# A change to a kernel

A Trainium2 kernel in raw Bass. Each change is traced through the code before it is run; then its result is given, and at the end why.

## The inputs

From the reference program:

~~~python
kernel_name = 'mk_pixart_resid_d1_seqx_r8_bc4d80'
~~~

The reference program's inputs, by name, type and shape:

~~~text
x: float32 [16, 128, 128]
ctx_1024: float32 [16, 128, 128]
cond_1024: float32 [16, 128]
L0_xcond_fusion_W: float32 [128, 256]
L0_xcond_fusion_b: float32 [128]
L0_xcond_ln_gamma: float32 [128]
L0_xcond_ln_beta: float32 [128]
L0_ffn_Wq: float32 [128, 128]
L0_ffn_bq: float32 [128]
L0_ffn_Wk: float32 [128, 128]
L0_ffn_bk: float32 [128]
L0_ffn_Wv: float32 [128, 128]
L0_ffn_bv: float32 [128]
L0_ffn_Wo: float32 [128, 128]
L0_ffn_bo: float32 [128]
L0_ffn_router_w: float32 [128, 1]
L0_ffn_router_b: float32 [1]
L0_ffn_W1: float32 [4, 128, 512]
L0_ffn_b1: float32 [4, 512]
L0_ffn_W2: float32 [4, 512, 128]
L0_ffn_b2: float32 [4, 128]
L0_ffn_ln1_g: float32 [128]
L0_ffn_ln1_b: float32 [128]
L0_ffn_ln2_g: float32 [128]
L0_ffn_ln2_b: float32 [128]
~~~

## The kernel

This version passes the check below. Parts that the changes do not touch are left out, as marked.

~~~python
from contextlib import ExitStack
import concourse.bass as bass
from concourse import mybir
F32 = mybir.dt.float32
BF16 = mybir.dt.bfloat16
F32R = mybir.dt.float32r
I32 = mybir.dt.int32
U32 = mybir.dt.uint32
ALU = mybir.AluOpType
ACT = mybir.ActivationFunctionType
AX = mybir.AxisListType
P = 128
CHUNK = 512
TPC = CHUNK // P
LAYERS = 4
NHEAD = 16
HD = P // NHEAD
NE = 4
DFF = 512
FC = DFF // P
EPS = 1e-5
# ... lines 22 to 29 stand in the diff
PAIRS = STEPS // 2
def build(nc, x, ctx_w, cond, fusion_w, fusion_b, ln_gamma, ln_beta, wq, bq, wk, bk, wv, bv, wo, bo,
          router_w, router_b, w1, b1, w2, b2, ln1_g, ln1_b, ln2_g, ln2_b, out):
    B, S, D = x.shape
    NT = B
    NG = NT // TPC
    assert (S, D) == (P, P) and NT % TPC == 0
    SCALE = float(HD) ** -0.5
    with ExitStack() as stack:
        def sb(name, shape, dt=F32):
            return stack.enter_context(nc.sbuf_tensor(name, shape, dt))
        def sem(name):
            return stack.enter_context(nc.semaphore(name))
        bank = [stack.enter_context(nc.psum_tensor(f"bank{i}", [P, 512], F32)) for i in range(8)]
        x_rows = sb("x_rows", [P, NT, P])
        ident = sb("ident", [P, P])
        rw_s = sb("rw_s", [P, 1])
        ident_bf = sb("ident_bf", [P, P], BF16)
        head_mask = sb("head_mask", [P, NHEAD])
# ... lines 49 to 51 left out
        ctx_rows = sb("ctx_rows", [P, LAYERS, P])
        gate_wT = sb("gate_wT", [P, LAYERS, P + 1])
        gate_cur = sb("gate_cur", [P, P + 1])
        fw_rows = sb("fw_rows", [P, 2, P])
        fwT = sb("fwT", [P, 2, P])
        vec_rows = sb("vec_rows", [NVEC, P])
        vec = sb("vec", [P, NVEC])
        wq_s, wk_s, wv_s, wo_s = (sb(n, [P, P]) for n in ("wq_s", "wk_s", "wv_s", "wo_s"))
# ... lines 60 to 66 stand in the diff
        z_buf, t_buf = z_and_t[:, 0], z_and_t[:, 1]
        a_buf = [sb("a_fwd", [P, 2, TPC, P]), sb("a_bwd", [P, 2, TPC, P])]
        with nc.sbuf_tensor("work", [P, NHEAD, CHUNK], F32) as work:
            pass
        q_m = sb("q_m", [P, NHEAD, CHUNK], F32R)
# ... lines 72 to 77 left out
        fus = sb("fus", [P, CHUNK])
        x1 = fus[:, :].rearrange("p (t c) -> p t c", c=P)
        xn = sb("xn", [P, TPC, P])
        xnb = sb("xnb", [P, TPC, P])
# ... lines 82 to 93 stand in the diff
        probs = sb("probs", [P, 2, NHEAD, P])
        diag = [h[d][:, 0:CHUNK].bitcast(BF16).rearrange("p (i q) -> p i q", q=P) for d in range(2)]
        def diag_of(j):
            return diag[j // 2][:, 4 * (j % 2):4 * (j % 2) + 4, :]
        w1_in = probs[:, 0, :, :].rearrange("p (e a) q -> p e (a q)", e=NE)
        sums = sb("sums", [P, P])
        att = sb("att", [P, CHUNK])
# ... lines 101 to 108 left out
        mask = sb("mask", [P, TPC, NE])
        maskT = fw_rows[0:TPC * NE, 0, :]
# ... lines 111 to 113 left out
        o_s = ctx_rows
        names = """x_in0 x_in1 x_in2 x_in3 ctx_in vec_in fw_in rw_in attw_in bc_in b2_in w1_in w1_split w2_in out_done
        ident_done ones_done pool_init mask_done x_norm x_rowsT x_cols prep_T prep_cols
# ... lines 117 to 123 stand in the diff
        def col(r):
            return vec[:, r:r + 1]
        def tiles(ap):
            return ap.rearrange("p (t c) -> p t c", c=P)
        def chunk_of(k):
            c = (k % STEPS) // 2
            return slice(c * CHUNK, (c + 1) * CHUNK)
        class Chain:
            def __init__(self, eng, sm, base=0):
                self.eng, self.sm, self.base, self.n = eng, sm, base, 0
            def mark(self, ins):
                ins.then_inc(self.sm, 1)
                self.n += 1
            def then(self, ins):
                self.mark(ins)
# ... lines 139 to 142 left out
        def token_stats(dve, ch, src, slot, first=0, between=None):
            for i in range(TPC):
                last = dve.bn_stats(st[:, slot, first + i, :], src(i))
                if i == TPC - 1:
                    ch.mark(last)
                if between:
                    between()
        class Coefficients:
            LINKS = 12
            def __init__(self, dve, ch, slot, n, at=0):
                self.dve, self.ch, self.i = dve, ch, at
# ... lines 154 to 167 left out
            def link(self, i):
# ... lines 169 to 180 left out
                if i == 2:
                    return dve.scalar_tensor_tensor(out=v, in0=m2, scalar=1.0 / P, in1=w,
                                                    op0=ALU.mult, op1=ALU.add)
                if i == 3:
                    return dve.tensor_scalar(w.bitcast(U32), v.bitcast(U32), 1, None, ALU.logical_shift_right)
                if i == 4:
                    return dve.tensor_scalar(y.bitcast(I32), w.bitcast(I32), -1.0, RSQRT_MAGIC,
                                             ALU.mult, ALU.add)
                if i < 11:
                    step, j = divmod(i - 5, 3)
                    half, one_and_half = RSQRT_STEPS[step]
                    if j == 0:
                        return dve.scalar_tensor_tensor(out=w, in0=y, scalar=-half, in1=y,
                                                        op0=ALU.mult, op1=ALU.mult)
                    if j == 1:
                        return dve.tensor_tensor(w, w, v, ALU.mult)
                    return dve.scalar_tensor_tensor(out=self.rstd if step else y, in0=w, scalar=one_and_half,
                                                    in1=y, op0=ALU.add, op1=ALU.mult)
                return dve.scalar_tensor_tensor(out=self.nmr, in0=msum, scalar=-0.5, in1=self.rstd,
                                                op0=ALU.mult, op1=ALU.mult)
        def normalise(dve, dst, src, slot, first=0, between=None):
            for i in range(TPC):
                last = dve.tensor_scalar(dst(i), src(i), co[:, slot, 0, first + i:first + i + 1],
                                         co[:, slot, 1, first + i:first + i + 1], ALU.mult, ALU.add)
# ... lines 205 to 212 left out
            return bank[6 + k % 2]
        block = stack.enter_context(nc.Block())
        @block.sync
# ... lines 216 to 222 stand in the diff
                    sp.dma_start(x_rows[:, 0:TPC, :], xr[:, 0:TPC, :]).then_inc(x_in[0], 16)
                    sp.dma_start(ctx_rows[:, :, :], ctx_w[0:LAYERS].rearrange("l h i -> h l i")).then_inc(s["ctx_in"], 16)
                sp.dma_start(vec_rows[r:r + v2.shape[0], :], v2).then_inc(s["vec_in"], 16)
                r += v2.shape[0]
            for c in range(1, NG):
                sp.dma_start(x_rows[:, TPC * c:TPC * (c + 1), :], xr[:, TPC * c:TPC * (c + 1), :]).then_inc(x_in[c], 16)
# ... lines 229 to 235 stand in the diff
            for t in range(TPC):
                sp.dma_start(b2_blk[NE * t:NE * t + NE, t, :], b2).then_inc(s["b2_in"], 16)
            sp.dma_start(w1_in, w1.rearrange("e d f -> d e f")).then_inc(s["w1_in"], 16)
            for e in range(NE):
                sp.dma_start(w2_s[:, e, :, :], w2[e].rearrange("(c f) d -> f c d", f=P)).then_inc(s["w2_in"], 16)
# ... lines 241 to 244 left out
            for i in range(2):
                sp.wait_ge(s["o_r"], NG + i)
                at = (NG - 1) * TPC + 2 * i
                sp.dma_start(out_v[:, at:at + 2, :], o_s[:, 2 * i:2 * i + 2, :]).then_inc(s["out_done"], 16)
            sp.wait_ge(s["out_done"], 16 * (NG + 1))
        @block.gpsimd
        def _(pool):
            pool.memset(ident[:, :], 0.0).then_inc(s["ident_done"], 1)
            pool.memset(ident_bf[:, :], 0.0).then_inc(s["ident_done"], 1)
            pool.wait_ge(s["ident_done"], 2)
            for m in (ident[:, :], ident_bf[:, :]):
                pool.affine_select(out=m, in_=m, compare_op=ALU.not_equal, fill=1.0, base=0,
                                   pattern=[[-1, P]], channel_multiplier=1).then_inc(s["ident_done"], 1)
            pool.memset(ones_bf[:, :], 1.0).then_inc(s["ones_done"], 1)
            pool.memset(b2_blk[:, :, :], 0.0).then_inc(s["pool_init"], 1)
            for d in range(2):
# ... lines 261 to 267 stand in the diff
                wait(pool, "s_ready", n - 2)
                pool.tensor_tensor(b_buf[:, i, :], z_buf[:, i, :], t_buf[:, i, :],
                                   ALU.mult).then_inc(s["decay"], dirs)
                for d in ((k % 2,) if dirs == 1 else (0, 1)):
                    keep = slice(1, P) if d == 0 else slice(0, P - 1)
                    pool.tensor_scalar(a_buf[d][:, (k // 2) % 2, :, keep], tiles(z_buf[:, i, :])[:, :, keep],
                                       -1.0, 1.0, ALU.mult, ALU.add).then_inc(s["decay"], 1)
            for k in range(0, STEPS, 2):
                decay(0, k, dirs=2)
# ... lines 277 to 288 stand in the diff
            for e in range(NE):
# ... lines 290 to 296 stand in the diff
                pool.tensor_tensor(xnb[:, :, :], xn[:, :, :], bo_bc[:, :].unsqueeze(1).to_broadcast([P, TPC, P]),
                                   ALU.add).then_inc(s["xnb_r"], 1)
            def add_expert(g, e):
                pool.wait_ge(s["ym_r"], NE * g + e + 1)
                if e == 1:
                    pool.wait_ge(s["acc0_r"], g + 1)
                else:
                    pool.wait_ge(s["acc_r"], (NE - 1) * g + e - 1)
                pool.tensor_tensor(acc[:, :, :], acc[:, :, :], ym[:, e % 2, :, :],
                                   ALU.add).then_inc(s["acc_r"], 1)
            def finish(g, last=False):
                pool.wait_ge(s["x1_r"], g + 1)
                pool.tensor_tensor(x1b[:, :, :], x_rows[:, bass.ds(g * TPC, TPC), :],
                                   b2ln_bc[:, :].unsqueeze(1).to_broadcast([P, TPC, P]),
                                   ALU.add).then_inc(s["fin_pool"], 1)
# ... lines 312 to 315 left out
                pool.tensor_tensor(o_s[:, :, :], xh2[:, :, :], g2_bc[:, :].unsqueeze(1).to_broadcast([P, TPC, P]),
                                   ALU.mult).then_inc(s["fin_pool"], 1)
                pool.wait_ge(s["fin_pool"], 2 * g + 2)
                pool.tensor_tensor(o_s[:, :, :], o_s[:, :, :], x1b[:, :, :], ALU.add).then_inc(s["o_r"], 1)
            def spread_shift(g, t):
                for j in range(4):
                    pool.wait_ge(s["mneg_r"], NHEAD * g + 4 * t + j + 1)
                    wait(pool, "st_p", NHEAD * g + 4 * t + j - 3)
                    pool.tensor_tensor(diag_of(j), ident_bf[:, :].unsqueeze(1).to_broadcast([P, 4, P]),
                                       mneg[:, t % 2, 4 * j:4 * j + 4].unsqueeze(2).to_broadcast([P, 4, P]),
                                       ALU.mult).then_inc(s["diag_r"], 1)
# ... lines 327 to 345 left out
            for e in range(1, NE - 1):
# ... lines 347 to 349 left out
        def _(pe):
            def turn(dst, src, n=P):
                return pe.transpose(dst, src, ident[0:n, 0:n])
            pe.wait_ge(s["ident_done"], 4)
            pe.wait_ge(s["ctx_in"], 16)
# ... lines 355 to 361 stand in the diff
                for t in range(TPC):
                    last = turn(rows_bank(c)[:, t * P:(t + 1) * P], n_buf[:, c, t, :])
                last.then_inc(s["x_rowsT"], 1)
# ... lines 365 to 378 left out
            def to_rows(l, k):
# ... lines 380 to 384 left out
                src = h[k % 2][:, chunk_of(k)]
                for t in range(TPC):
                    dst = rows_bank(k)[:, t * P:(t + 1) * P]
                    pe.matmul(dst, s_buf[:, k % 4, t * P:(t + 1) * P], ident[:, :], is_transpose=True,
                              start=True, stop=False)
                    last = pe.matmul(dst, src[:, t * P:(t + 1) * P], ident[:, :], is_transpose=True,
# ... lines 391 to 401 left out
            pe.wait_ge(s["pool_init"], 3)
# ... lines 403 to 448 left out
            def stack_keys(g):
# ... lines 450 to 452 left out
                wait(pe, "mx_r", NHEAD * g)
                wait(pe, "exp_r", NHEAD * g)
# ... lines 455 to 478 left out
            def score_for_max(g, t, j):
# ... lines 480 to 482 left out
                wait(pe, "mx_r", NHEAD * g + 4 * t + j - 1)
# ... lines 484 to 486 left out
                last.then_inc(s["sc_p"], 1)
            def shifted_scores(g, t, between=None):
                for j in range(4):
                    wait(pe, "exp_r", NHEAD * g + 4 * t + j - 1)
                    dst = bank[2 + j % 2]
                    k_t, q_t = k_st[:, j, t * P:(t + 1) * P], q_m[:, 4 * j:4 * j + 4, t * P:(t + 1) * P]
                    pe.matmul(dst[:, :], k_t, q_t, start=True, stop=False, skip_group_check=True)
                    pe.wait_ge(s["diag_r"], NHEAD * g + 4 * t + j + 1)
                    last = pe.matmul(dst[:, :], ones_bf[:, :], diag_of(j), start=False, stop=True, skip_group_check=True)
                    last.then_inc(s["st_p"], 1)
# ... lines 497 to 502 left out
            def weighted_values(g, t, moe):
                pe.wait_ge(s["exp_r"], NHEAD * g + 4 * t + 4)
                if t == 0:
                    pe.wait_ge(s["v_r"], g + 1)
                    if moe:
                        pe.wait_ge(s["acc0_r"], g)
# ... lines 509 to 518 stand in the diff
                for t in range(TPC):
                    last = pe.matmul(bank[4][:, t * P:(t + 1) * P], att[:, t * P:(t + 1) * P], wo_s[:, :],
                                     start=True, stop=True)
                last.then_inc(s["wo_p"], 1)
            def back_to_cols(g, moe):
                pe.wait_ge(s["xh1_r"], g + 1)
                if moe:
                    pe.wait_ge(s["relu_r"], NE * FC * g)
                for t in range(TPC):
                    last = turn(bank[6][:, t * P:(t + 1) * P], xh[:, t, :])
                last.then_inc(s["xh1T_p"], 1)
            def router(g, more):
                pe.wait_ge(s["xaT_s"], g + 1)
                for t in range(TPC):
                    pe.matmul(bank[4][:, t * P:(t + 1) * P], xaT[:, t * P:(t + 1) * P], ident[:, :],
# ... lines 534 to 536 left out
                wait(pe, "ym_r", NE * g)
# ... lines 538 to 540 left out
                last.then_inc(s["key_p"], 1)
            def turn_mask(g):
                pe.wait_ge(s["mask_r"], g + 1)
                turn(bank[5][0:TPC * NE, 0:P], mask[:, :, :].rearrange("p t e -> p (t e)")).then_inc(s["maskT_p"], 1)
# ... lines 545 to 548 left out
            def hidden(g, e, behind=(), flip=0, pieces=range(FC)):
                for c in pieces:
# ... lines 551 to 553 left out
                    wait(pe, "relu_r", NE * FC * g + FC * e + c - 1)
                    at, dst = slice(c * P, (c + 1) * P), bank[6 + (c + flip) % 2]
                    pe.matmul(dst[:, :], w1_hi[:, e, at], xa_hi[:, :], start=True, stop=False)
                    pe.matmul(dst[:, :], w1_lo[:, e, at], xa_hi[:, :], start=False, stop=False)
                    if e == 0 and c == 0:
                        pe.wait_ge(s["xa_lo_r"], g + 1)
                    pe.matmul(dst[:, :], w1_hi[:, e, at], xa_lo[:, :], start=False, stop=True).then_inc(s["hid_p"], 1)
            def expert_out(g, e, t, dst=bank[5], final=False):
                if t == 0:
                    pe.wait_ge(s["relu_r"], NE * FC * g + FC * (e + 1))
                    if dst is not bank[5]:
                        pe.wait_ge(s["mx_r"], NHEAD * NG)
                    elif e:
                        pe.wait_ge(s["ym_r"], NE * g + e)
# ... lines 568 to 577 left out
            def group(g, moe=True, more=True):
# ... lines 579 to 585 left out
                if more:
                    if moe:
                        pe.wait_ge(s["relu_r"], NE * FC * m + 2 * FC)
# ... lines 589 to 619 left out
                elif moe:
                    expert(m, 2)
                    pe.wait_ge(s["relu_r"], NE * FC * g)
# ... lines 623 to 628 left out
                hidden(g, 0, (("xa_hi_r", g + 1), ("v_r", g + 2)) if more else (("xa_hi_r", g + 1), ("xa_hi_r", g + 1)),
# ... lines 630 to 646 left out
            to_rows(LAYERS - 1, STEPS - 3)
            pe.wait_ge(s["h_ready"], (LAYERS - 1) * STEPS + 2)
            pe.wait_ge(s["gated"], LAYERS * STEPS)
            fusion(0, bank[0])
            to_cols(LAYERS - 1, STEPS - 6)
            to_cols(LAYERS - 1, STEPS - 5)
            to_rows(LAYERS - 1, STEPS - 2)
            turn_fusion(0, bank[1])
            to_rows(LAYERS - 1, STEPS - 1)
            to_cols(LAYERS - 1, STEPS - 4)
            to_cols(LAYERS - 1, STEPS - 3)
            turn_xn(0, bank[0])
            pe.wait_ge(s["attw_in"], 64)
            queries_keys(0, bank[0], bank[1])
            window(LAYERS - 1, PAIRS + 2, gates=False)
            pe.wait_ge(s["ones_done"], 1)
# ... lines 663 to 673 stand in the diff
                group(g)
            group(NG - 1, more=False)
            hidden(NG - 1, 2)
# ... lines 677 to 682 left out
        def _(act):
            act.wait_ge(s["ident_done"], 4)
            act.activation(key[:, :], ident[:, 0:TPC], ACT.Sigmoid)
            act.wait_ge(s["prep_T"], 1)
            act.activation(gate_wT[:, :, 0:P], tiles(bank[0][:, :]), ACT.Identity).then_inc(s["prep_cols"], 1)
            act.wait_ge(s["prep_T"], 2)
            act.activation(vec[:, :], bank[1][:, 0:NVEC], ACT.Identity)
            act.activation(gate_wT[:, :, P], bank[1][:, R_COND:R_COND + LAYERS], ACT.Identity).then_inc(s["prep_cols"], 1)
            act.wait_ge(s["prep_cols"], 2)
            def x_cols(c):
                act.wait_ge(s["x_rowsT"], c + 1)
                act.activation(xT[:, c * CHUNK:(c + 1) * CHUNK], rows_bank(c)[:, :], ACT.Identity).then_inc(s["x_cols"], 1)
            def gates(l, k, layer0=False):
# ... lines 696 to 699 left out
                src = u_bank(k, layer0)[:, :]
                bias = gate_wT[:, 0, P:P + 1] if layer0 else gate_cur[:, P:P + 1]
                act.activation(z_buf[:, i, :], src, ACT.Sigmoid, bias=bias)
                act.activation(t_buf[:, i, :], src, ACT.Tanh, bias=bias).then_inc(s["gated"], dirs)
            def norm(l, k):
# ... lines 705 to 708 left out
                for t in range(TPC):
                    last = act.activation(n_buf[:, k % 4, t, :], rows_bank(k)[:, t * P:(t + 1) * P], ACT.Identity,
                                          scale=co[:, slot, 0, TPC + t:TPC + t + 1],
                                          bias=co[:, slot, 1, TPC + t:TPC + t + 1])
                last.then_inc(s["n_act"], 1)
            def affine(l, k):
                wait(act, "cols_ready", l * STEPS + k + 1)
                act.activation(h[k % 2][:, chunk_of(k)], cols_bank(k)[:, :], ACT.Identity,
                               scale=col(R_GAMMA), bias=col(R_BETA)).then_inc(s["h_ready"], 1)
# ... lines 718 to 728 left out
            for j in range(PAIRS):
# ... lines 730 to 732 left out
                if j == 1:
                    act.wait_ge(s["prep_T"], 3)
                    act.activation(fwT[:, :, :], bank[6][:, 0:2 * P].rearrange("p (a h) -> p a h", a=2),
                                   ACT.Identity).then_inc(s["prep_cols"], 1)
            with act.Fori(1, LAYERS) as l:
                act.wait_ge(s["u_ready"], l * STEPS)
                act.wait_ge(s["gated"], l * STEPS)
                act.activation(gate_cur[:, :], gate_wT[:, bass.ds(l, 1), :].rearrange("p o c -> p (o c)"),
                               ACT.Identity).then_inc(s["w_cur"], 1)
# ... lines 742 to 744 left out
            def fusion(g, src=bank[6]):
                act.wait_ge(s["fus_p"], g + 1)
                act.activation(fus[:, :], src[:, :], ACT.Identity, bias=col(R_FB)).then_inc(s["fus_s"], 1)
            def xn_cols(g, src=bank[6]):
                act.wait_ge(s["xnT_p"], g + 1)
                act.activation(xnT[:, :], src[:, :], ACT.Identity).then_inc(s["xnT_s"], 1)
            def queries_keys(g, q_bank=bank[6], k_bank=bank[7]):
                act.wait_ge(s["k_p"], g + 1)
                act.activation(k_hi[:, :], k_bank[:, :], ACT.Identity, bias=col(R_BK)).then_inc(s["k_hi_r"], 1)
                act.wait_ge(s["q_p"], g + 1)
                act.activation(q_hi[:, :], q_bank[:, :], ACT.Identity, bias=col(R_BQ)).then_inc(s["q_hi_r"], 1)
            def key_stacks(g):
                for j in (0, 2):
                    act.wait_ge(s["ks_p"], 4 * g + j + 1)
                    act.activation(k_st[:, j, :], bank[j][:, :], ACT.Identity).then_inc(s["ks_act"], 1)
            def query_heads(g, n):
                j = QUADS_ACT[not isinstance(g, int) or g > 0][n]
                act.wait_ge(s["qs_p"], 4 * g + j + 1)
                for i in range(4):
                    last = act.activation(q_m[:, 4 * j + i, :], bank[j][:, :], ACT.Identity, scale=quad_mask[:, i:i + 1])
                last.then_inc(s["qm_act"], 1)
            def exps(g, t, between=None):
                wait(act, "pv_p", TPC * g + t - 1)
                for j in range(4):
                    act.wait_ge(s["st_p"], NHEAD * g + 4 * t + j + 1)
                    act.activation(probs[:, t % 2, 4 * j:4 * j + 4, :], tiles(bank[2 + j % 2][:, :]), ACT.Exp,
                                   scale=SCALE).then_inc(s["exp_r"], 1)
                    if between and j >= 1:
# ... lines 773 to 782 stand in the diff
                    act.activation(dst[:, :], bank[6][:, :], ACT.Identity, scale=col(R_G1),
                                   bias=col(R_B1LN)).then_inc(s[done], 1)
            def relu(g, e, flip=0, pieces=range(FC)):
                for c in pieces:
                    act.wait_ge(s["hid_p"], NE * FC * g + FC * e + c + 1)
                    act.activation(hid[:, e % 2, c, :], bank[6 + (c + flip) % 2][:, :], ACT.Relu,
                                   bias=col(R_B1 + FC * e + c)).then_inc(s["relu_r"], 1)
            def mask_rows(g):
                act.wait_ge(s["maskT_p"], g + 1)
                act.activation(maskT[:, :], bank[5][0:TPC * NE, 0:P], ACT.Identity).then_inc(s["maskT_s"], 1)
            def group(g, moe=True, more=True):
                m = g - 1
                if more:
# ... lines 796 to 815 stand in the diff
                        relu(m, 3, pieces=range(2))
                    query_heads(g + 1, 1)
                    if moe:
# ... lines 819 to 824 left out
            norm(LAYERS - 1, STEPS - 5)
            fusion(0, bank[0])
            affine(LAYERS - 1, STEPS - 6)
            affine(LAYERS - 1, STEPS - 5)
            window(LAYERS - 1, PAIRS + 1, gated=False)
            norm(LAYERS - 1, STEPS - 1)
            xn_cols(0, bank[0])
            queries_keys(0, bank[0], bank[1])
# ... lines 833 to 838 stand in the diff
            query_heads(0, 0)
            query_heads(0, 1)
            group(0, moe=False)
# ... lines 842 to 844 left out
            for e in range(1, NE):
                relu(NG - 1, e)
        @block.vector
        def _(dve):
# ... lines 849 to 851 left out
            def x_stats(chunks):
                for i, c in enumerate(chunks):
# ... lines 854 to 856 left out
            def x_norm(chunks, links):
                ch.then(links.finish())
                for i, c in enumerate(chunks):
# ... lines 860 to 864 left out
            dve.reduce_sum(head_mask[:, :], ident[:, :].rearrange("p (h y) -> p h y", y=HD),
# ... lines 866 to 869 left out
            for blocks, n, value in ((sel_k[:, :, 0:2, :], 2, 0.0), (sel_k[:, :, 4:6, :], 2, 0.0), (sel_k[:, :, 2:4, :], 2, 1.0),
                                     (sel_q[:, :, 0::2, :], 3, 0.0), (sel_q[:, :, 1::2, :], 2, 1.0)):
                eye = ident[:, :].rearrange("p (j c) -> p j c", c=32).unsqueeze(2).to_broadcast([P, 4, n, 32])
                last = dve.tensor_scalar(blocks, eye, value, None, ALU.mult)
            last.then_inc(s["mask_done"], 1)
            dve.wait_ge(s["pool_init"], 5)
# ... lines 876 to 881 left out
            def scan(ch, l, k, clipped, layer0=False):
# ... lines 883 to 889 left out
                dve.tensor_tensor_scan(out_s, a, b, 0.0, ALU.mult, ALU.add).then_inc(s["s_ready"], 1)
# ... lines 891 to 951 left out
            class Norm:
# ... lines 953 to 960 left out
                def finish(self, ch, dst, name):
                    ch.then(self.co.finish())
                    normalise(dve, dst, self.src, 2).then_inc(s[name], 1)
            def front_rows(ch, g, fused=bank[7]):
                dve.wait_ge(s["fusT_p"], g + 1)
                x_g = x_rows[:, bass.ds(g * TPC, TPC), :]
                ch.then(dve.tensor_tensor(x1[:, :, :], tiles(fused[:, :]), x_g, ALU.add))
# ... lines 968 to 973 left out
            ch = Chain(dve, s["dve1"], before + (LAYERS - 1) * PER_LAYER)
            window(ch, LAYERS - 1, PAIRS, scans=False)
            front = front_rows(ch, 0, fused=bank[1])
            window(ch, LAYERS - 1, PAIRS + 1, scans=False, side=front, before_norm=lambda: finish_front(ch, 0, front))
            def low_parts(g, q_bank=bank[6], k_bank=bank[7]):
                for lo, hi, src, bias, ready, done in ((k_lo, k_hi, k_bank, R_BK, "k_hi_r", "k_lo_r"),
                                                       (q_lo, q_hi, q_bank, R_BQ, "q_hi_r", "q_lo_r")):
                    dve.wait_ge(s[ready], g + 1)
                    dve.scalar_tensor_tensor(out=lo[:, :], in0=src[:, :], scalar=col(bias), in1=hi[:, :].bitcast(F32),
                                             op0=ALU.add, op1=ALU.subtract).then_inc(s[done], 1)
# ... lines 984 to 987 left out
            def query_heads(g):
                for j in QUADS_DVE[not isinstance(g, int) or g > 0]:
                    dve.wait_ge(s["qs_p"], 4 * g + j + 1)
                    for i in range(4):
                        last = dve.tensor_scalar(q_m[:, 4 * j + i, :], bank[j][:, :], quad_mask[:, i:i + 1], None,
                                                 ALU.mult)
# ... lines 994 to 1004 stand in the diff
                    at = slice(4 * j, 4 * j + 4)
                    dve.wait_ge(s["mx_r"], NHEAD * g + 4 * t + j + 1)
                    dve.tensor_scalar(mneg[:, t % 2, at], mx[:, t % 2, at], -1.0, None, ALU.mult).then_inc(s["mneg_r"], 1)
                for j in range(4):
                    dve.wait_ge(s["sc_p"], NHEAD * g + 4 * t + j + 1)
                    dve.reduce_max(mx[:, t % 2, 4 * j:4 * j + 4], tiles(bank[j % 2][:, :]),
                                   AX.X).then_inc(s["mx_r"], 1)
                    between()
                    if j == 0:
                        wait(dve, "diag_r", NHEAD * g + 4 * t - 4)
                    else:
# ... lines 1016 to 1030 stand in the diff
                dve.wait_ge(s["xnb_r"], g + 1)
                dve.tensor_tensor(r1[:, :, :], tiles(bank[4][:, :]), xnb[:, :, :], ALU.add).then_inc(s["r1_r"], 1)
                dve.wait_ge(s["r1_r"], g + 1)
                return Norm(ch, lambda i: r1[:, i, :])
            def floor(ch, dst, src, flag):
                ch.then(dve.tensor_copy(ki[:, :], src))
                ch.then(dve.tensor_copy(dst, ki[:, :]))
                ch.then(dve.tensor_tensor(flag, dst, src, ALU.is_gt))
                ch.then(dve.tensor_tensor(dst, dst, flag, ALU.subtract))
            def xa_low(g):
                dve.wait_ge(s["xa_hi_r"], g + 1)
                dve.tensor_tensor(xa_lo[:, :], xaT[:, :], xa_hi[:, :].bitcast(F32), ALU.subtract).then_inc(s["xa_lo_r"], 1)
            def route(ch, g):
                dve.wait_ge(s["key_p"], g + 1)
                ch.then(dve.tensor_scalar(key[:, :], bank[5][:, 0:TPC], rb_bc[:, :], None, ALU.add))
                fl, quarter, fq, flag = (kf[:, i, :] for i in range(4))
                floor(ch, fl, key[:, :], flag)
                ch.then(dve.tensor_scalar(quarter, fl, 1.0 / NE, None, ALU.mult))
                floor(ch, fq, quarter, flag)
                ch.then(dve.scalar_tensor_tensor(out=fl, in0=fq, scalar=-float(NE), in1=fl, op0=ALU.mult, op1=ALU.add))
                wait(dve, "maskT_p", g)
                for e in range(NE):
                    last = dve.tensor_scalar(mask[:, :, e], fl, float(e), None, ALU.is_equal)
                last.then_inc(s["mask_r"], 1)
            def masked(g, e, src=bank[5]):
                dve.wait_ge(s["y_p"], NE * g + e + 1)
                if e == 3:
                    dve.wait_ge(s["acc_r"], 3 * g + 1)
                dve.tensor_tensor(ym[:, e % 2, :, :], tiles(src[:, :]),
                                  mask[:, :, e:e + 1].to_broadcast([P, TPC, P]), ALU.mult).then_inc(s["ym_r"], 1)
            def first_expert(g):
                masked(g, 0)
                dve.wait_ge(s["b2_p"], g + 1)
                dve.wait_ge(s["ym_r"], NE * g + 1)
                dve.tensor_tensor(acc[:, :, :], ym[:, 0, :, :], tiles(bank[4][:, :]), ALU.add).then_inc(s["acc0_r"], 1)
# ... lines 1066 to 1068 left out
            def finish_second(ch, g, norm):
                wait(dve, "o_r", g)
                dve.wait_ge(s["xh1T_p"], min(g + 2, NG) if isinstance(g, int) else g + 2)
                norm.finish(ch, lambda i: xh2[:, i, :], "xh2_r")
            def group(ch, g, moe=True, more=True):
# ... lines 1074 to 1101 left out
                wait(dve, "xh1T_p", g)
                norm.finish(ch, lambda i: xh[:, i, :], "xh1_r")
# ... lines 1104 to 1117 left out
            low_parts(0, bank[0], bank[1])
            key_stacks(0)
            dve.wait_ge(s["s_ready"], LAYERS * STEPS)
# ... lines 1121 to 1128 stand in the diff
            with dve.Fori(1, NG - 1) as g:
                ch = Chain(dve, s["dve2"], (g - 1) * PER_GROUP + before)
                group(ch, g)
# ... lines 1132 to 1139 left out
            for i in range(TPC + 2):
                if i < TPC:
                    dve.wait_ge(s["y_tile"], i + 1)
                    ch.mark(dve.tensor_tensor(ym[:, 1, i, :], bank[i][:, i * P:(i + 1) * P],
                                              mask[:, i, NE - 1:NE].to_broadcast([P, P]), ALU.mult))
                    masks.append(ch.n)
                if 1 <= i <= TPC:
                    dve.wait_ge(ch.sm, ch.base + masks[i - 1])
                    ch.mark(dve.tensor_tensor(acc[:, i - 1, :], acc[:, i - 1, :], ym[:, 1, i - 1, :], ALU.add))
# ... lines 1149 to 1152 left out
            ch.mark(last)
# ... lines 1154 to 1158 left out
            gamma = g2_bc[:, :].unsqueeze(1).to_broadcast([P, 2, P])
            for i in (0, 2):
                ch.mark(dve.tensor_tensor(o_s[:, i:i + 2, :], xh2[:, i:i + 2, :], gamma, ALU.mult))
            for i in (0, 2):
                dve.wait_ge(ch.sm, ch.base + ch.n - (i == 0))
                dve.tensor_tensor(o_s[:, i:i + 2, :], o_s[:, i:i + 2, :], x1b[:, i:i + 2, :], ALU.add).then_inc(s["o_r"], 1)
# ... lines 1165 to 1185 left out
~~~

## The check

Each version is built for the chip and then run in the instruction-level simulator with its race detector on. The run must end, and the outputs must be finite and agree with the reference within bounds. A version can fail by a data race, a semaphore race, a deadlock, NaN or inf, wrong values, a read of memory that it has not written, or a refusal by the build. The simulator fills memory that was never written with NaN and refuses most reads of bytes that still belong to an earlier tile.

## Change 1, to the kernel above

~~~diff
--- before.py
+++ after.py
@@ -22,8 +22,8 @@
 CLAMP_LO, CLAMP_HI = 1e-8, 1.0 - 1e-8
 RSQRT_MAGIC = float(0x5F1FFF77)
 RSQRT_STEPS = ((0.7038757896311395, 1.6818510386049268), (0.50000015752812, 1.5000004725843))
-VPITCH = 2048 + 128
-R_COND, R_GAMMA, R_BETA, R_FB, R_BQ, R_BK, R_G1, R_B1LN, R_B1 = 0, 4, 5, 6, 7, 8, 9, 10, 11
+VW = 32
+R_COND, R_GAMMA, R_BETA, R_FB, R_BQ, R_BK, R_G1, R_B1LN, R_BV, R_B1 = 0, 4, 5, 6, 7, 8, 9, 10, 11, 12
 NVEC = R_B1 + NE * FC
 STEPS = 8
 QUADS_ACT, QUADS_DVE = ((0, 2), (0, 2, 3)), ((1, 3), (1,))
@@ -60,7 +60,7 @@
         w1_hi, w1_lo = (sb(n, [P, NE, DFF], F32R) for n in ("w1_hi", "w1_lo"))
         w2_s = sb("w2_s", [P, NE, FC, P])
         rb_bc = sb("rb_bc", [P, 1])
-        bv_bc, bo_bc, g2_bc, b2ln_bc = (sb(n, [P, P]) for n in ("bv_bc", "bo_bc", "g2_bc", "b2ln_bc"))
+        bo_bc, g2_bc, b2ln_bc = (sb(n, [P, P]) for n in ("bo_bc", "g2_bc", "b2ln_bc"))
         b2_blk = sb("b2_blk", [TPC * NE, TPC, P])
         h = [sb("h_fwd", [P, NT * P]), sb("h_bwd", [P, NT * P])]
         z_and_t = sb("z_and_t", [P, 2, 4, CHUNK])
@@ -82,12 +82,15 @@
         xnT = sb("xnT", [P, CHUNK])
         q_hi, q_lo, k_hi, k_lo = (sb(n, [P, CHUNK], F32R) for n in ("q_hi", "q_lo", "k_hi", "k_lo"))
         k_st = sb("k_st", [P, NHEAD // 4, CHUNK], F32R)
-        v_z = sb("v_z", [P, TPC, VPITCH])
-        def v_blocks(off):
-            return v_z[:, :, off:off + 8 * 136].rearrange("p t (h y) -> p t h y", y=136)[:, :, :, 0:HD]
-        v_dims = (v_blocks(0), v_blocks(1024 + 64))
-        def ones_in_v(t):
-            return v_blocks(64)[:, t], v_blocks(1024)[:, t]
+        v_z = sb("v_z", [P, TPC * NHEAD * VW + 3 * (VW + HD)])
+        ones_z = sb("ones_z", [P, 4, VW])
+        bv_cols = sb("bv_cols", [P, P])
+        def v_block(t, hh):
+            at = (t * NHEAD + hh) * VW
+            return v_z[:, at:at + VW]
+        def v_dims(j):
+            at = j * (VW + HD)
+            return v_z[:, at:at + TPC * 4 * 4 * VW].rearrange("p (n y) -> p n y", y=4 * VW)[:, :, 0:HD]
         mx = sb("mx", [P, 2, NHEAD])
         mneg = sb("mneg", [P, 2, NHEAD], BF16)
         ones_bf = sb("ones_bf", [P, P], BF16)
@@ -117,7 +120,7 @@
         w_cur u_ready gated decay s_ready rows_ready coef n_dve n_act cols_ready h_ready dve1
         fus_p fus_s fusT_p x1_r xn_r xnT_p xnT_s q_p q_hi_r q_lo_r k_p k_hi_r k_lo_r v_p v_r
         ks_p ks_act ks_dve qs_p qm_act qm_dve xnb_r
-        sc_p mx_r mneg_r diag_r st_p exp_r pv_p sums_r att_r wo_p r1_r xh1_r xh1T_p xaT_s xa_hi_r xa_lo_r key_p mask_r
+        sc_p mx_r mneg_r diag_r st_p exp_r pv_p att_r bv_c bvo_p bo_r wo_p r1_r xh1_r xh1T_p xaT_s xa_hi_r xa_lo_r key_p mask_r
         maskT_p maskT_s b2_p hid_p relu_r y_p y_tile ym_r acc0_r acc_r xh2_r fin_pool o_r dve2""".split()
         s = {n: sem(n) for n in names}
         x_in = [s[f"x_in{i}"] for i in range(NG)]
@@ -216,7 +219,7 @@
         def _(sp):
             xr = x.rearrange("b s d -> s b d")
             r = 0
-            for v in (cond[0:LAYERS, :], ln_gamma, ln_beta, fusion_b, bq, bk, ln1_g, ln1_b,
+            for v in (cond[0:LAYERS, :], ln_gamma, ln_beta, fusion_b, bq, bk, ln1_g, ln1_b, bv,
                       b1.rearrange("e (c d) -> (e c) d", d=P)):
                 v2 = v if len(v.shape) == 2 else v.rearrange("(o d) -> o d", o=1)
                 if r == 0:
@@ -229,7 +232,7 @@
             sp.dma_start(fw_rows[:, :, :], fusion_w.rearrange("h (a i) -> h a i", a=2)).then_inc(s["fw_in"], 16)
             for t, w in ((wq_s, wq), (wk_s, wk), (wv_s, wv), (wo_s, wo)):
                 sp.dma_start(t[:, :], w).then_inc(s["attw_in"], 16)
-            for t, v in ((bv_bc, bv), (bo_bc, bo), (g2_bc, ln2_g), (b2ln_bc, ln2_b), (rb_bc, router_b)):
+            for t, v in ((bo_bc, bo), (g2_bc, ln2_g), (b2ln_bc, ln2_b), (rb_bc, router_b)):
                 sp.dma_start(t[:, :], v.rearrange("(o d) -> o d", o=1).to_broadcast([P, v.shape[0]])).then_inc(s["bc_in"], 16)
             sp.dma_start(rw_s[:, :], router_w).then_inc(s["rw_in"], 16)
             sp.wait_ge(s["pool_init"], 1)
@@ -261,7 +264,8 @@
                 pool.memset(h[d][:, :], 0.0).then_inc(s["pool_init"], 1)
             pool.memset(a_buf[0][:, :, :, 0:1], 0.0).then_inc(s["pool_init"], 1)
             pool.memset(a_buf[1][:, :, :, P - 1:P], 0.0).then_inc(s["pool_init"], 1)
-            pool.memset(v_z[:, 0, :], 0.0).then_inc(s["pool_init"], 1)
+            pool.memset(ones_z[:, :, :], 0.0).then_inc(s["pool_init"], 1)
+            pool.memset(v_z[:, :], 0.0).then_inc(s["pool_init"], 1)
             def decay(l, k, dirs=1):
                 n, i = l * STEPS + k, k % 4
                 wait(pool, "gated", n + dirs)
@@ -277,12 +281,9 @@
             with pool.Fori(1, LAYERS) as l:
                 for k in range(STEPS):
                     decay(l, k)
-            for t in range(1, TPC):
-                pool.memset(v_z[:, t, :], 0.0).then_inc(s["pool_init"], 1)
-            pool.wait_ge(s["pool_init"], 5 + TPC)
-            for t in range(TPC):
-                for o in ones_in_v(t):
-                    pool.memset(o, 1.0).then_inc(s["pool_init"], 1)
+            pool.wait_ge(s["pool_init"], 7)
+            for j in range(4):
+                pool.memset(ones_z[:, j, j * HD:(j + 1) * HD], 1.0).then_inc(s["pool_init"], 1)
             pool.wait_ge(s["w1_in"], 16)
             for e in range(NE):
                 pool.tensor_scalar(w1_hi[:, e, :], w1_in[:, e, :], 1.0, 1.0, ALU.mult, ALU.mult).then_inc(s["w1_split"], 1)
@@ -290,7 +291,7 @@
                 pool.wait_ge(s["w1_split"], NE + e)
                 pool.tensor_tensor(w1_lo[:, e, :], w1_in[:, e, :], w1_hi[:, e, :].bitcast(F32),
                                    ALU.subtract).then_inc(s["w1_split"], 1)
-            pool.wait_ge(s["bc_in"], 16 * 5)
+            pool.wait_ge(s["bo_r"], 1)
             def residual(g):
                 pool.wait_ge(s["xn_r"], g + 1)
                 wait(pool, "r1_r", g)
@@ -355,7 +356,7 @@
             for l in range(LAYERS):
                 last = turn(bank[0][:, l * P:(l + 1) * P], ctx_rows[:, l, :])
             last.then_inc(s["prep_T"], 1)
-            pe.wait_ge(s["vec_in"], 16 * 9)
+            pe.wait_ge(s["vec_in"], 16 * 10)
             turn(bank[1][:, 0:NVEC], vec_rows[:, :], NVEC).then_inc(s["prep_T"], 1)
             def turn_x(c):
                 pe.wait_ge(s["x_norm"], c + 1)
@@ -509,10 +510,12 @@
                 else:
                     pe.wait_ge(s["att_r"], TPC * g + t)
                 for half in range(2):
-                    for i in range(8):
-                        hh = 8 * half + i
-                        last = pe.matmul(bank[4][:, half * P:(half + 1) * P], v_z[:, t, hh * P:(hh + 1) * P],
-                                         probs[:, t % 2, hh, :], start=(i == 0), stop=(i == 7))
+                    for j in range(4):
+                        for i in range(4):
+                            hh = 4 * i + j
+                            last = pe.matmul(bank[4][32 * i:32 * i + 32, half * P:(half + 1) * P],
+                                             ones_z[:, j, :] if half else v_block(t, hh),
+                                             probs[:, t % 2, hh, :], start=(j == 0), stop=(j == 3))
                 last.then_inc(s["pv_p"], 1)
             def project(g):
                 pe.wait_ge(s["att_r"], TPC * (g + 1))
@@ -663,11 +666,13 @@
             pe.wait_ge(s["mask_done"], 3)
             stack_keys(0)
             stack_queries(0)
+            pe.wait_ge(s["bv_c"], 1)
+            pe.matmul(bank[4][:, 0:P], bv_cols[:, :], wo_s[:, :], start=True, stop=True).then_inc(s["bvo_p"], 1)
             for j in range(4):
                 score_for_max(0, 0, j)
             pe.wait_ge(s["h_ready"], LAYERS * STEPS)
             values(0)
-            for name, v in (("w1_split", 2 * NE), ("w2_in", 64), ("b2_in", 64), ("rw_in", 16), ("pool_init", 5 + 3 * TPC)):
+            for name, v in (("w1_split", 2 * NE), ("w2_in", 64), ("b2_in", 64), ("rw_in", 16), ("pool_init", 11)):
                 pe.wait_ge(s[name], v)
             group(0, moe=False)
             with pe.Fori(1, NG - 1) as g:
@@ -773,10 +778,6 @@
                         between(j - 1)
                 if between:
                     between(3)
-            def prob_sums(g, t):
-                act.wait_ge(s["pv_p"], TPC * g + t + 1)
-                act.activation(sums[64:128, :], bank[4][64:128, 0:P], ACT.Identity)
-                act.activation(sums[0:64, :], bank[4][0:64, P:2 * P], ACT.Identity).then_inc(s["sums_r"], 1)
             def xa_cols(g):
                 act.wait_ge(s["xh1T_p"], g + 1)
                 for dst, done in ((xaT, "xaT_s"), (xa_hi, "xa_hi_r")):
@@ -796,20 +797,16 @@
                     fusion(g + 1)
                 exps(g, 0, between=(lambda c: relu(m, 1, flip=more, pieces=(c,))) if moe else None)
                 exps(g, 1)
-                prob_sums(g, 0)
                 exps(g, 2)
-                prob_sums(g, 1)
                 if more:
                     xn_cols(g + 1)
                 exps(g, 3, between=(lambda c: relu(m, 2, flip=more, pieces=(c,))) if moe else None)
                 if more:
                     queries_keys(g + 1)
-                prob_sums(g, 2)
                 if more:
                     key_stacks(g + 1)
                 else:
                     relu(m, 3)
-                prob_sums(g, 3)
                 if more:
                     query_heads(g + 1, 0)
                     if moe:
@@ -833,6 +830,7 @@
             affine(LAYERS - 1, STEPS - 2)
             affine(LAYERS - 1, STEPS - 1)
             key_stacks(0)
+            act.activation(bv_cols[:, :], ident[:, :], ACT.Identity, scale=0.0, bias=col(R_BV)).then_inc(s["bv_c"], 1)
             act.wait_ge(s["mask_done"], 3)
             act.wait_ge(s["s_ready"], LAYERS * STEPS)
             act.wait_ge(s["cols_ready"], LAYERS * STEPS)
@@ -994,11 +992,9 @@
                     last.then_inc(s["qm_dve"], 1)
             def value_rows(g, src_bank=bank[7]):
                 dve.wait_ge(s["v_p"], g + 1)
-                for half, dst in enumerate(v_dims):
-                    at = slice(64 * half, 64 * half + 64)
-                    src = tiles(src_bank[:, :])[:, :, at].rearrange("p t (h y) -> p t h y", y=HD)
-                    bias = bv_bc[:, at].rearrange("p (h y) -> p h y", y=HD).unsqueeze(1).to_broadcast([P, TPC, 8, HD])
-                    last = dve.tensor_tensor(dst, src, bias, ALU.add)
+                for j in range(4):
+                    src = src_bank[:, :].rearrange("p (n y) -> p n y", y=4 * HD)[:, :, j * HD:(j + 1) * HD]
+                    last = dve.tensor_copy(v_dims(j), src)
                 last.then_inc(s["v_r"], 1)
             def maxima(g, t, between=no_link):
                 def negate(j):
@@ -1016,15 +1012,13 @@
                         negate(j - 1)
                 negate(3)
             def attended(ch, g, t, between=no_link):
-                dve.wait_ge(s["sums_r"], TPC * g + t + 1)
+                dve.wait_ge(s["pv_p"], TPC * g + t + 1)
                 if t == 0:
                     wait(dve, "wo_p", g)
-                ch.mark(dve.reciprocal(sums[:, :], sums[:, :]))
+                ch.mark(dve.reciprocal(sums[:, :], bank[4][:, P:2 * P]))
                 between()
                 dve.wait_ge(ch.sm, ch.base + ch.n)
-                at = slice(t * P, (t + 1) * P)
-                dve.tensor_tensor(att[0:64, at], bank[4][0:64, 0:P], sums[64:128, :], ALU.mult)
-                dve.tensor_tensor(att[64:128, at], bank[4][64:128, P:2 * P], sums[0:64, :],
+                dve.tensor_tensor(att[:, t * P:(t + 1) * P], bank[4][:, 0:P], sums[:, :],
                                   ALU.mult).then_inc(s["att_r"], 1)
             def first_norm(ch, g):
                 dve.wait_ge(s["wo_p"], g + 1)
@@ -1121,8 +1115,10 @@
             dve.wait_ge(s["cols_ready"], LAYERS * STEPS)
             query_heads(0)
             maxima(0, 0)
-            dve.wait_ge(s["pool_init"], 5 + 3 * TPC)
-            dve.wait_ge(s["bc_in"], 16 * 5)
+            dve.wait_ge(s["pool_init"], 7)
+            dve.wait_ge(s["bc_in"], 16 * 4)
+            dve.wait_ge(s["bvo_p"], 1)
+            dve.tensor_tensor(bo_bc[:, :], bank[4][:, 0:P], bo_bc[:, :], ALU.add).then_inc(s["bo_r"], 1)
             value_rows(0)
             group(ch, 0, moe=False)
             before, PER_GROUP = ch.n, 3 * (Norm.LINKS + 1) + 1 + TPC + 11
~~~

### Trace

1. The hunks in order.
- Constants: `VPITCH` goes, `VW = 32` comes, `R_BV = 11`, `R_B1 = 12`, so `NVEC` is 28.
- Buffers: `bv_bc` goes. `v_z` becomes flat with 2168 columns. `ones_z`, `bv_cols`, `v_block` and `v_dims(j)` are new.
- Semaphores: `sums_r` goes; `bv_c`, `bvo_p`, `bo_r` come.
- SP: `bv` joins the vector rows; `bc_in` has four DMAs.
- Pool: `ones_z` and all of `v_z` are zeroed early, four ones memsets follow, and `bo_r` is awaited.
- PE: `vec_in` 160, column-tiled `weighted_values`, a bias matmul into bank 4, `pool_init` 11.
- ACT: `prob_sums` and its four calls go; `bv_cols` is produced.
- DVE: `value_rows`, `attended` and a startup add into `bo_bc` change.

2. Vector rows. The list gives cond rows 0 to 3, then gamma 4, beta 5, fusion_b 6, bq 7, bk 8, ln1_g 9, ln1_b 10, bv 11, and 16 rows of b1 at 12 to 27. These match the constants. There are 1 + 8 + 1 = 10 DMAs, so 160 is the full count. The transpose uses `ident[0:28, 0:28]` and fills `bank[1][:, 0:28]`, all of which `vec` copies.

3. Where do the values land? `v_dims(j)` starts at 40j and takes the first 8 of every 128 columns, n = 0..15. With n = 4t + i the address is 128n + 40j = 32(16t + 4i + j) + 8j: block (t, hh = 4i + j), columns 8j to 8j+7. The source column is 32n + 8j = 128t + 8(4i + j), which is head hh of tile t.
- First: t=0, i=0, j=0: 0 to 0.
- Middle: t=1, i=2, j=3: n=6, destination 888 = 32·27 + 24, source 216 = 128 + 88, head 11.
- Last: n=15, j=3: destination 2040 to 2047, source 504 to 511.
- The j=3 slice ends at 120 + 2048 = 2168, exactly the allocation. The other 24 columns of each block stay zero.

4. The PE output. Head 4i+j contributes to partitions 32i + 8j..+7, which is 8·hh. The four j sum into one 32-row output, the other rows receiving zeros. `ones_z[:, j, 8j:8j+8]` gives the probability sum on the same rows. Both halves cover all 128 partitions, so `bank[4][:, 0:256]` is fully written.

5. Do the starts destroy open groups? At j=0 each of the four i has `start=True` in the same bank. The Trainium skill's PSUM page states that the clear covers the bank times only the quadrants written. Each i owns one quadrant, so i=1 leaves quadrant 0 alone. The half=1 starts clear bits over half 0's columns too, yet half 0 had its j=3 stop earlier and gets no further matmul; its data survives. Output starts 0/32/64/96 are legal column tiles, with K = 128 at row 0, so there is a single row tile and no row-tile collision.

6. `attended`. The wait on `pv_p` ≥ 4g+t+1 precedes `reciprocal(sums, bank[4][:, 128:256])`; the chain wait then precedes the multiply of `bank[4][:, 0:128]` by `sums`. Each instruction has one PSUM input. One `ch.mark` remains, so `PER_GROUP` with its `TPC` term still fits. PE writes bank 4 again for t>0 only after `att_r` ≥ 4g+t, and `project` after 4(g+1). Overwriting `sums` at t+1 follows that same handshake.

7. What went with `prob_sums`? ACT loses waits on `pv_p` 4g+1..4g+4. `exps(g, t)` still waits 4g+t-1: for t=2 that is 4g+1, covering the use of slot 0 at t=0; for the next group's t=0 it is 4g+3, counting the old t=2; for its t=1, 4g+4. `k_st` and `q_m` writes wait `ks_p` and `qs_p`; `stack_keys` itself waits `exp_r` for the whole prior group. The ReLUs wait `hid_p`, PE's own count. Whether `hid[1]` is free for `relu(m, 3)` hinges on the PE group order, partly left out; PE waits `relu_r` at 16m+8 in the next group, consistent with expert 1 running ahead of it. Nothing printed shows a dependence on the removed waits.

8. Bias folding. `bv_cols[k, m] = 0·ident + bv[k]`, so the matmul gives Σk bv[k]·wo[k, n] on every row m. Softmax weights sum to one, so adding this to `bo_bc` equals adding bv to V before `wo_s`. `wo_s` is covered by `attw_in` 64 earlier on PE, and `vec` by `prep_cols` on ACT.

9. Is bank 4 free for it? Bank 4's earlier role (`rows_bank`) is left out. The matmul waits `bv_c`, which ACT issues after its last `affine` and `key_stacks(0)`; ACT is strict FIFO, so ACT's scan-phase reads are over. Afterwards DVE reads bank 4 behind `bvo_p`, then `value_rows(0)` raises `v_r`. PE waits `v_r` ≥ 1 before `weighted_values(0, 0)`, and DVE FIFO order puts the bias read before that increment. Printed PE work in between uses banks 0 and 1; `value_rows` reads bank 7.

10. Does the new handshake close a cycle? ACT reaches `bv_c` before `query_heads(0, 0)`, needing `ks_p` 1 and 3, raised by PE earlier. PE issues `bvo_p` before the scores. DVE does `maxima(0, 0)`, where the `diag_r` bound is negative, then the add and `bo_r`. Pool waits `bo_r` before `spread_shift`, but DVE needs no Pool shift to get there. The chain advances.

11. Pool counts: b2_blk 1, h 3, a_buf 5, ones_z 6, v_z 7, ones 11. PE's wait of 3 and DVE's of 5 still name the same work; 7 covers zeroed `v_z` before DVE writes; Pool's own 7 orders the ones memsets; PE's 11 covers them. `bc_in` 64 is all four DMAs, and Pool gets `g2_bc` and `b2ln_bc` ordering through `bo_r`. SBUF shrinks, since `v_z` drops from 8704 to 2168 floats per partition.

12. Weighing. No fault follows from the printed lines. The riskiest new access is the interleaved starts in bank 4, closed by one quadrant per i and half 0 finishing first; next is the startup matmul into bank 4, closed by `bv_c`, `bvo_p` and `v_r`. What remains is the unseen earlier use of bank 4 and any builder check on column tiles. The forecast is a pass.

Verdict before the run: it passes the check (chance of passing: 80 in 100).

### Result

The version passed the check. It also gave the right result on a Trainium2 chip.

## Why change 1 passed

A near version produced NaN or inf:

~~~text
NonfiniteError: sums has 6144 nonfinite elements, 75%
~~~

From that version to this one (the hunks that bear on the fault; 11 others are left out):

~~~diff
--- before.py
+++ after.py
@@ -23,6 +23,6 @@
 RSQRT_MAGIC = float(0x5F1FFF77)
 RSQRT_STEPS = ((0.7038757896311395, 1.6818510386049268), (0.50000015752812, 1.5000004725843))
-VPITCH = 2048 + 128
-R_COND, R_GAMMA, R_BETA, R_FB, R_BQ, R_BK, R_G1, R_B1LN, R_B1 = 0, 4, 5, 6, 7, 8, 9, 10, 11
+VW = 32
+R_COND, R_GAMMA, R_BETA, R_FB, R_BQ, R_BK, R_G1, R_B1LN, R_BV, R_B1 = 0, 4, 5, 6, 7, 8, 9, 10, 11, 12
 NVEC = R_B1 + NE * FC
 STEPS = 8
@@ -83,10 +83,13 @@
         q_hi, q_lo, k_hi, k_lo = (sb(n, [P, CHUNK], F32R) for n in ("q_hi", "q_lo", "k_hi", "k_lo"))
         k_st = sb("k_st", [P, NHEAD // 4, CHUNK], F32R)
-        v_z = sb("v_z", [P, TPC, VPITCH])
-        def v_blocks(off):
-            return v_z[:, :, off:off + 8 * 136].rearrange("p t (h y) -> p t h y", y=136)[:, :, :, 0:HD]
-        v_dims = (v_blocks(0), v_blocks(1024 + 64))
-        def ones_in_v(t):
-            return v_blocks(64)[:, t], v_blocks(1024)[:, t]
+        v_z = sb("v_z", [P, TPC * NHEAD * VW + 3 * (VW + HD)])
+        ones_z = sb("ones_z", [P, 4, VW])
+        bv_cols = sb("bv_cols", [P, P])
+        def v_block(t, hh):
+            at = (t * NHEAD + hh) * VW
+            return v_z[:, at:at + VW]
+        def v_dims(j):
+            at = j * (VW + HD)
+            return v_z[:, at:at + TPC * 4 * 4 * VW].rearrange("p (n y) -> p n y", y=4 * VW)[:, :, 0:HD]
         mx = sb("mx", [P, 2, NHEAD])
         mneg = sb("mneg", [P, 2, NHEAD], BF16)
@@ -262,5 +265,6 @@
             pool.memset(a_buf[0][:, :, :, 0:1], 0.0).then_inc(s["pool_init"], 1)
             pool.memset(a_buf[1][:, :, :, P - 1:P], 0.0).then_inc(s["pool_init"], 1)
-            pool.memset(v_z[:, 0, :], 0.0).then_inc(s["pool_init"], 1)
+            pool.memset(ones_z[:, :, :], 0.0).then_inc(s["pool_init"], 1)
+            pool.memset(v_z[:, :], 0.0).then_inc(s["pool_init"], 1)
             def decay(l, k, dirs=1):
                 n, i = l * STEPS + k, k % 4
@@ -278,10 +282,7 @@
                 for k in range(STEPS):
                     decay(l, k)
-            for t in range(1, TPC):
-                pool.memset(v_z[:, t, :], 0.0).then_inc(s["pool_init"], 1)
-            pool.wait_ge(s["pool_init"], 5 + TPC)
-            for t in range(TPC):
-                for o in ones_in_v(t):
-                    pool.memset(o, 1.0).then_inc(s["pool_init"], 1)
+            pool.wait_ge(s["pool_init"], 7)
+            for j in range(4):
+                pool.memset(ones_z[:, j, j * HD:(j + 1) * HD], 1.0).then_inc(s["pool_init"], 1)
             pool.wait_ge(s["w1_in"], 16)
             for e in range(NE):
@@ -513,6 +514,7 @@
                         for i in range(4):
                             hh = 4 * i + j
-                            last = pe.matmul(bank[4][32 * i:32 * i + 32, half * P:(half + 1) * P], v_z[:, t, hh * 32:(hh + 1) * 32],
-                                         probs[:, t % 2, hh, :], start=(j == 0), stop=(j == 3))
+                            last = pe.matmul(bank[4][32 * i:32 * i + 32, half * P:(half + 1) * P],
+                                             ones_z[:, j, :] if half else v_block(t, hh),
+                                             probs[:, t % 2, hh, :], start=(j == 0), stop=(j == 3))
                 last.then_inc(s["pv_p"], 1)
             def project(g):
@@ -775,8 +779,4 @@
                 if between:
                     between(3)
-            def prob_sums(g, t):
-                act.wait_ge(s["pv_p"], TPC * g + t + 1)
-                act.activation(sums[64:128, :], bank[4][64:128, 0:P], ACT.Identity)
-                act.activation(sums[0:64, :], bank[4][0:64, P:2 * P], ACT.Identity).then_inc(s["sums_r"], 1)
             def xa_cols(g):
                 act.wait_ge(s["xh1T_p"], g + 1)
@@ -996,9 +993,7 @@
             def value_rows(g, src_bank=bank[7]):
                 dve.wait_ge(s["v_p"], g + 1)
-                for half, dst in enumerate(v_dims):
-                    at = slice(64 * half, 64 * half + 64)
-                    src = tiles(src_bank[:, :])[:, :, at].rearrange("p t (h y) -> p t h y", y=HD)
-                    bias = bv_bc[:, at].rearrange("p (h y) -> p h y", y=HD).unsqueeze(1).to_broadcast([P, TPC, 8, HD])
-                    last = dve.tensor_tensor(dst, src, bias, ALU.add)
+                for j in range(4):
+                    src = src_bank[:, :].rearrange("p (n y) -> p n y", y=4 * HD)[:, :, j * HD:(j + 1) * HD]
+                    last = dve.tensor_copy(v_dims(j), src)
                 last.then_inc(s["v_r"], 1)
             def maxima(g, t, between=no_link):
@@ -1018,13 +1013,11 @@
                 negate(3)
             def attended(ch, g, t, between=no_link):
-                dve.wait_ge(s["sums_r"], TPC * g + t + 1)
+                dve.wait_ge(s["pv_p"], TPC * g + t + 1)
                 if t == 0:
                     wait(dve, "wo_p", g)
-                ch.mark(dve.reciprocal(sums[:, :], sums[:, :]))
+                ch.mark(dve.reciprocal(sums[:, :], bank[4][:, P:2 * P]))
                 between()
                 dve.wait_ge(ch.sm, ch.base + ch.n)
-                at = slice(t * P, (t + 1) * P)
-                dve.tensor_tensor(att[0:64, at], bank[4][0:64, 0:P], sums[64:128, :], ALU.mult)
-                dve.tensor_tensor(att[64:128, at], bank[4][64:128, P:2 * P], sums[0:64, :],
+                dve.tensor_tensor(att[:, t * P:(t + 1) * P], bank[4][:, 0:P], sums[:, :],
                                   ALU.mult).then_inc(s["att_r"], 1)
             def first_norm(ch, g):
~~~

The change is easiest to break in the match between what each matmul slices and where the values and ones lie. The near version already had 32-row output tiles, but sliced `v_z[:, t, hh * 32:(hh + 1) * 32]` from the old layout. There, blocks of 8 repeat every 136 columns: values from 0 and ones from 64 in the first half. The 16 slices reach only columns 0 to 511, so nonzero data fell on output rows 0–7, 40–47, 80–87 and 120–127. The other rows were zero in both halves. `prob_sums` copied them and the reciprocal made them infinite.

Recount for `sums[64:128, :]`: 16 of 64 rows are nonzero, so 48 · 128 = 6144 of 8192, the 75% in the message. The other half gives the same count; likely the check fired where `attended` reads one half.

This version's `v_block(t, hh)` and `v_dims(j)` agree: head 4i + j sits at columns 8j to 8j+7 of its own block. `ones_z[:, j, :] if half` puts the sum on the same rows, so every row of `bank[4][:, P:2 * P]` holds a positive sum. The layout rule comes from the code. That the four starts in one bank do not clear each other comes from the Trainium skill's PSUM page: the clear covers only written quadrants.

The trace in hindsight. The forecast was right. Steps 3 and 4 decided it: the block addresses, and values and sums on the same 8·hh rows. Step 5 closed the starts by quadrant.

Step 9 has a false remark: "Printed PE work in between uses banks 0 and 1". `shifted_scores` must run before `weighted_values`, whose wait is on `exp_r`, and it writes `bank[2 + j % 2]`; `value_rows` shows that `values(0)` fills bank 7. None is bank 4, so the conclusion stands.

Bank 4's earlier use and the PE order behind `hid` rested on left-out lines. The pass with the race detector settles both for the simulator. It settles the builder's view of the column tiles too; the separate chip run gave the right result.

To carry over. When matmul outputs are split into 32-partition tiles, recompute for every tile which columns of the stationary buffer it slices and check that the writer's layout puts both values and ones there, so that no row reaching a reciprocal is zero.
